# A change to a kernel

A Trainium2 kernel in raw Bass. Each change is traced through the code before it is run; then its result is given, and at the end why.

## The inputs

From the reference program:

~~~python
kernel_name = 'mk_cond_resid_d2_seqx_r8_a81c6f'
~~~

The reference program's inputs, by name, type and shape:

~~~text
x: float32 [128, 32, 128]
cond_8: float32 [128, 8]
L0_cond_skill_gate: float32 [8, 128, 512]
L0_cond_skill_up: float32 [8, 128, 512]
L0_cond_skill_down: float32 [8, 512, 128]
L0_cond_shared_gate: float32 [128, 512]
L0_cond_shared_up: float32 [128, 512]
L0_cond_shared_down: float32 [512, 128]
L1_cond_W_base: float32 [128, 128]
L1_cond_b_base: float32 [128]
L1_cond_As: float32 [8, 16, 128]
L1_cond_Bs: float32 [8, 128, 16]
~~~

## The kernel

This version passes the check below.

~~~python
from contextlib import ExitStack
import numpy as np
import concourse.bass as bass
from concourse import mybir
P = 128
B, S, H, I = 128, 32, 128, 512
E, K = 8, 2
R, LORA_SCALE = 16, 2.0
NUM_MOE_LAYERS = 12
T = 16
N = T * S
TILES = B // T
FIRST = 3
NB = I // P
GU = 2 * I
WC = GU + NB * H
NC = 3
CH = WC // NC
WARM = 10
MARK = 5
SETS = 4
PAIRS = 2
ROWS = {"s": T, "f": T, "h": T // 2, "q": T // 4}
STEPS = {"s": NB, "f": NB, "h": NB // 2, "q": NB // 4}
FULLS, HALVES, QUARTERS = 12, 7, 8
HALF_AT = FULLS * T
QUARTER_AT = HALF_AT + HALVES * T // 2
SLOTS = QUARTER_AT + QUARTERS * T // 4
QUANTA = SLOTS // (T // 4)
ROUTED = "h" "fq" "fh" "fq" "fhq" "fh" "fq" "fh" "fq" "fhq" "fh" "fq" "fq"
UNITS = len(ROUTED)
KINDS = "s" * FIRST + ROUTED + "s" * (TILES - FIRST)
ALL = len(KINDS)
LATE = FIRST + UNITS
BEGIN = [sum(STEPS[k] for k in KINDS[:v]) for v in range(ALL + 1)]
FLOW = [(v, j) for v in range(ALL) for j in range(STEPS[KINDS[v]])]
EARLY = BEGIN[FIRST]
def nth(v):
    return KINDS[:v].count(KINDS[v])
def slot_of(v):
    return {"f": T * nth(v), "h": HALF_AT + T // 2 * nth(v), "q": QUARTER_AT + T // 4 * nth(v)}[KINDS[v]]
def tile_of(v):
    return nth(v)
def split_plan():
    due = []
    for v in range(FIRST, LATE):
        first = BEGIN[v]
        last = {"f": (first - 2, first, first + 1), "h": (first - 2, first - 1, first),
                "q": (first - 2, first - 2, first - 1)}[KINDS[v]]
        due += [(last[c], v, c) for c in range(NC)]
    plan = {}
    room = [1.0] * len(FLOW)
    for last, v, c in sorted(due, reverse=True):
        by_pool = KINDS[v] == "q" and c == NC - 1
        at = last
        while not by_pool and room[at] < 1.0:
            at -= 1
        if not by_pool:
            room[at] -= 1.0
        plan.setdefault(at, []).append((v, c))
    return {at: sorted(chunks) for at, chunks in plan.items()}
SPLITS = split_plan()
FINISH = {BEGIN[v + 1] + (1 if v >= LATE - 2 else 2): v for v in range(ALL - 1)}
C_TRI, C_ONE, C_STEP, C_TRI8, C_CEIL, C_TILE, C_OWN, C_B, C_IOTA, C_ID, C_END = np.cumsum(
    [0, P, P, 7 * E, E * E, E // 2, UNITS, 2 * UNITS, 1, SLOTS, P]).tolist()
C_EARLY = C_IOTA + E
def constants():
    c = np.zeros((P, C_END), np.float32)
    i = np.arange(P)
    c[:, C_TRI:C_ONE] = i[:, None] < i[None, :]
    c[:, C_ID:C_END] = np.eye(P)
    c[:, C_ONE:C_STEP] = 1.0
    c[:, C_IOTA:C_ID] = np.arange(SLOTS)
    c[:, C_B] = i
    full, half, quarter = T * np.arange(E) + 12, T // 2 * np.arange(2 * E) + 4, T // 4 * np.arange(4 * E)
    c[:, C_STEP:C_TRI8] = np.concatenate([full, half, quarter])
    e = np.arange(E)
    c[:, C_TRI8:C_CEIL] = (e[None, :] < e[:, None]).reshape(1, -1)
    c[:, C_CEIL:C_TILE] = 2 * np.arange(E // 2)
    slot = np.array([slot_of(v) for v in range(FIRST, LATE)])
    kind = np.array(list(ROUTED))
    c[:, C_TILE:C_OWN] = slot / T
    at_half = np.where(kind == "f", np.where(slot == HALF_AT - T, slot // 8 + 1, QUANTA), slot // 8)
    c[:, C_OWN:C_B:2] = QUANTA // 2 - 1 - at_half
    c[:, C_OWN + 1:C_B:2] = np.where(kind == "q", QUANTA - 1 - slot // 4, -1)
    return c
def moe_lora_kernel(nc, xT, cond, condT, skill_w, shared_w, lora_w, bias, const, outT):
    f32, f32r = mybir.dt.float32, mybir.dt.float32r
    i32, u32 = mybir.dt.int32, mybir.dt.uint32
    ALU, ACT, AX = mybir.AluOpType, mybir.ActivationFunctionType, mybir.AxisListType
    ENG = mybir.EngineType
    ds = bass.ds
    with ExitStack() as ctx:
        def sb(name, shape, dt=f32):
            return ctx.enter_context(nc.sbuf_tensor(name, shape, dt))
        def raw_and_low(name):
            at = nc.sbuf_base
            low = sb(f"{name}_lo", [P, WC], f32r)
            return nc.alloc_sbuf_tensor_at(f"{name}_raw", [P, WC], f32, offset=at), low
        def bank(name):
            return ctx.enter_context(nc.psum_tensor(name, [P, N], f32))
        def sem(name):
            return ctx.enter_context(nc.semaphore(name))
        acc = sb("acc", [P, B * S])
        x_hl = sb("x_hl", [P, 2, B * S], f32r)
        y = sb("y", [P, SLOTS * S])
        w_hi = [sb(f"w_hi{i}", [P, WC], f32r) for i in range(SETS)]
        w_raw, w_lo = zip(*(raw_and_low(f"w{i}") for i in range(SETS)))
        sh_hi = sb("sh_hi", [P, WC], f32r)
        sh_raw, sh_lo = raw_and_low("sh")
        xg = {k: [sb(f"xg_{k}{i}", [P, 2, ROWS[k] * S], f32r) for i in range(2)] for k in "fhq"}
        g = [sb(f"g{i}", [P, N]) for i in range(NB)]
        a_hi = [sb(f"a_hi{j}", [P, N], f32r) for j in range(NB)]
        a_lo = [sb(f"a_lo{j}", [P, N], f32r) for j in range(NB)]
        lora_raw = sb("lora_raw", [P, 3 * P])
        lora_hi = sb("lora_hi", [P, 3 * P], f32r)
        lora_lo = sb("lora_lo", [P, 3 * P], f32r)
        bias_sb = sb("bias_sb", [P, 1])
        cond_er = sb("cond_er", [P, B])
        pair = [sb(f"pair{i}", [P, N]) for i in range(PAIRS)]
        z_hi, z_lo = [w_hi[i][:, 0:N] for i in range(2)], [w_lo[i][:, 0:N] for i in range(2)]
        h_hi, h_lo = w_hi[2][:, 0:N], w_lo[2][:, 0:N]
        h_last = y[:, 0:N]
        M, O, A = 7 * E * E, 3 * E * E, 2 * E * UNITS
        more = y[:, 0:M].rearrange("p (e t) -> p e t", e=E)
        before = y[:, M:M + O].rearrange("p (k e f) -> p k e f", k=3, e=E)
        own = y[0:1, M + O:M + O + A].rearrange("p (u k e) -> p u k e", k=2, e=E)
        past = y[0:1, M + O + A:M + O + A + UNITS * (3 * E - 1)].rearrange("p (u e) -> p u e", u=UNITS)
        const_sb = sb("const_sb", [P, C_END])
        logits = sb("logits", [P, E])
        negmax = sb("negmax", [P, 2])
        expd = sb("expd", [P, E])
        expsum = sb("expsum", [P, 2])
        gelu_unused = sb("gelu_unused", [P, 1])
        probs = sb("probs", [P, E])
        top = sb("top", [P, 8])
        top_i = sb("top_i", [P, 8], u32)
        top_f = sb("top_f", [P, K])
        hot = sb("hot", [P, K, E])
        chosen = sb("chosen", [P, E])
        topsum = sb("topsum", [P, 2])
        wn = sb("wn", [P, 3, K])
        w_rep = sb("w_rep", [P, 2, K, P], f32r)
        b_rep = sb("b_rep", [P, P], f32r)
        pos_rep = sb("pos_rep", [P, K, P], f32r)
        ident = sb("ident", [P, P], f32r)
        whole = sb("whole", [P, 3, E])
        quanta = sb("quanta", [P, E])
        pairs = sb("pairs", [P, E // 2])
        odd_pairs = sb("odd_pairs", [P, 1])
        past_full = sb("past_full", [P, E])
        less_half = sb("less_half", [P, E])
        to_half = sb("to_half", [P, E])
        to_quarter = sb("to_quarter", [P, E])
        moved_quarter = sb("moved_quarter", [P, E])
        moved = sb("moved", [P, E])
        at_full = sb("at_full", [P, E])
        place_k = sb("place_k", [P, K, E])
        pos = sb("pos", [P, K])
        expert_f = sb("expert_f", [1, UNITS])
        at_slot = sb("at_slot", [P, K, SLOTS], f32r)
        w_slot = sb("w_slot", [P, SLOTS])
        expert_i = sb("expert_i", [1, 32], i32)
        slot_i = sb("slot_i", [1, SLOTS], i32)
        pos_i = sb("pos_i", [1, B, K], i32)
        G = [bank("G0"), bank("G1")]
        U = [bank("U0"), bank("U1")]
        D = [bank("D0"), bank("D1")]
        HB, OB = bank("HB"), bank("OB")
        POS = SLOTS
        def small(k, n=1):
            return D[0][:, k * E:(k + n) * E]
        both, starts, odd_total = small(0), small(1, 3).rearrange("p (k e) -> p k e", k=3), small(4)[:, 0:1]
        rest, after_half, moved_half, place = small(5), small(6), small(7), small(8)
        half_shift, quarter_shift, numbers = small(9), small(10), small(11)
        owner = small(12, 2).rearrange("p (k e) -> p k e", k=2)
        tri = small(E + 8, E).rearrange("p (e f) -> p e f", f=E)
        cond_in, const_in, const_rest_in = sem("cond_in"), sem("const_in"), sem("const_rest_in")
        x0_in, shared_in = sem("x0_in"), [sem(f"shared{k}_in") for k in range(NC)]
        x_in = [sem(f"x{t}_in") for t in range(1, TILES)]
        lora_in, bias_in, cond_er_in = sem("lora_in"), sem("bias_in"), sem("cond_er_in")
        raw_in = [sem(f"raw{i}_in") for i in range(SETS)]
        warm_ready, negmax_ready, exp_done = sem("warm_ready"), sem("negmax_ready"), sem("exp_done")
        chosen_ready, counts_done, pos_ready = sem("chosen_ready"), sem("counts_done"), sem("pos_ready")
        weights_ready, w_rep_done, rep_ready = sem("weights_ready"), sem("w_rep_done"), sem("rep_ready")
        expert_ready, slots_ready = sem("expert_ready"), sem("slots_ready")
        tables_done, tables_ready = sem("tables_done"), sem("tables_ready")
        sh_hi_done, sh_lo_done = sem("sh_hi_done"), [sem(f"sh_lo{k}_done") for k in range(NC)]
        x_hi_done, x0_lo_done, x_lo_done = sem("x_hi_done"), sem("x0_lo_done"), sem("x_lo_done")
        lora_ready, lora_hi_done, lora_split = sem("lora_ready"), sem("lora_hi_done"), sem("lora_split")
        whi_done = [sem(f"whi{c}_done") for c in range(NC)]
        wlo_done = [sem(f"wlo{c}_done") for c in range(NC)]
        quarter_wlo_done = sem("quarter_wlo_done")
        gathered = {k: sem(f"gathered_{k}") for k in "fhq"}
        gate_done, up_done, down_done = sem("gate_done"), sem("up_done"), sem("down_done")
        gelu_done, mul_done = sem("gelu_done"), sem("mul_done")
        ahi_done, alo_done = sem("ahi_done"), sem("alo_done")
        y_done = sem("y_done")
        pair_done, pairs_added = sem("pair_done"), sem("pairs_added")
        zhi_done, zlo_done = sem("zhi_done"), sem("zlo_done")
        h_done, hw_done = sem("h_done"), sem("hw_done")
        hhi_done, hlo_done = sem("hhi_done"), sem("hlo_done")
        o_done, out_ready, stored = sem("o_done"), sem("out_ready"), sem("stored")
        dve_step = sem("dve_step")
        block = ctx.enter_context(nc.Block())
        def cols(t, n=N):
            return slice(t * n, (t + 1) * n)
        def chunk(k):
            return slice(k * CH, (k + 1) * CH)
        def w_set(v):
            return (v - FIRST) % SETS
        def weights(v):
            return (sh_hi, sh_lo) if KINDS[v] == "s" else (w_hi[w_set(v)], w_lo[w_set(v)])
        def before_quarters(v):
            return v - FIRST - KINDS[:v].count("q")
        @block.sync
        def _(sp):
            sp.dma_start(logits[:], cond).then_inc(cond_in, 16)
            def load_shared(k):
                sp.dma_start(sh_raw[:, chunk(k)], shared_w[:, chunk(k)]).then_inc(shared_in[k], 16)
            sp.dma_start(acc[:, 0:N], xT[:, 0:N]).then_inc(x0_in, 16)
            sp.dma_start(const_sb[:, 0:C_EARLY], const[:, 0:C_EARLY]).then_inc(const_in, 16)
            load_shared(1)
            load_shared(2)
            for t in range(1, TILES):
                sp.dma_start(acc[:, cols(t)], xT[:, cols(t)]).then_inc(x_in[t - 1], 16)
            sp.dma_start(const_sb[:, C_EARLY:], const[:, C_EARLY:]).then_inc(const_rest_in, 16)
            def fetch(v):
                if v - SETS >= FIRST:
                    sp.wait_ge(down_done, v - SETS + 1)
                e = sp.value_load(expert_i[0:1, v - FIRST:v - FIRST + 1], min_val=0, max_val=E - 1)
                sp.dma_start(w_raw[w_set(v)][:], skill_w[ds(e, 1)].rearrange("e p c -> p (e c)")
                             ).then_inc(raw_in[w_set(v)], 16)
            sp.wait_ge(expert_ready, 1)
            for v in range(FIRST, FIRST + SETS):
                fetch(v)
            sp.dma_start(lora_raw[:], lora_w).then_inc(lora_in, 16)
            sp.dma_start(bias_sb[:], bias).then_inc(bias_in, 16)
            for r in range(R):
                sp.dma_start(cond_er[r:P:R, :], condT).then_inc(cond_er_in, 16)
            for v in range(FIRST + SETS, LATE):
                fetch(v)
            for t in range(TILES):
                sp.wait_ge(out_ready, t + 1)
                sp.dma_start(outT[:, cols(t)], acc[:, cols(t)]).then_inc(stored, 16)
            sp.wait_ge(stored, 16 * TILES)
        @block.tensor
        def _(pe):
            def product(out, lhs, rhs, start, stop):
                pe.matmul(out, lhs[0], rhs[0], start=start, stop=False)
                pe.matmul(out, lhs[0], rhs[1], start=False, stop=False)
                return pe.matmul(out, lhs[1], rhs[0], start=False, stop=stop)
            def first_product(w, rhs):
                pe.wait_ge(x_hi_done, 1)
                pe.wait_ge(sh_hi_done, 1)
                pe.matmul(G[0][:], w[0][:, 0:P], rhs[0], start=True, stop=False)
                pe.wait_ge(x0_lo_done, 1)
                pe.matmul(G[0][:], w[0][:, 0:P], rhs[1], start=False, stop=False)
                pe.wait_ge(sh_lo_done[0], 1)
                return pe.matmul(G[0][:], w[1][:, 0:P], rhs[0], start=False, stop=True)
            def gate_and_up(q):
                v, j = FLOW[q]
                kind, w = KINDS[v], weights(v)
                blocks, n = NB // STEPS[kind], ROWS[kind] * S
                if kind == "s":
                    rhs = tuple(x_hl[:, k, cols(tile_of(v))] for k in range(2))
                    if j == 0 and 0 < v < FIRST:
                        pe.wait_ge(x_hi_done, v + 1)
                        pe.wait_ge(x_lo_done, v)
                    if v == 0 and j == 2:
                        pe.wait_ge(sh_lo_done[1], 1)
                else:
                    x = xg[kind][nth(v) % 2]
                    rhs = (x[:, 0, :], x[:, 1, :])
                    if j == 0:
                        pe.wait_ge(gathered[kind], nth(v) + 1)
                        pe.wait_ge(wlo_done[0], v - FIRST + 1)
                    if blocks * (j + 1) > NB // 2:
                        pe.wait_ge(wlo_done[1], v - FIRST + 1)
                if q >= 2:
                    pe.wait_ge(gelu_done, q - 1)
                if q == 0:
                    last = first_product(w, rhs)
                else:
                    for i in range(blocks):
                        c = 2 * (blocks * j + i) * P
                        last = product(G[q % 2][:, i * n:(i + 1) * n], (w[0][:, c:c + P], w[1][:, c:c + P]),
                                       rhs, True, True)
                last.then_inc(gate_done, 1)
                if q == 0:
                    count_products()
                if q >= 2:
                    pe.wait_ge(alo_done if q < EARLY + 2 else mul_done, q - 1)
                for i in range(blocks):
                    c = 2 * (blocks * j + i) * P + P
                    last = product(U[q % 2][:, i * n:(i + 1) * n], (w[0][:, c:c + P], w[1][:, c:c + P]),
                                   rhs, True, True)
                last.then_inc(up_done, 1)
            def down(q):
                v, j = FLOW[q]
                kind, w = KINDS[v], weights(v)
                blocks, n = NB // STEPS[kind], ROWS[kind] * S
                if j == 0:
                    if v >= 2:
                        pe.wait_ge(y_done, v - 1)
                    if v == 0:
                        pe.wait_ge(sh_lo_done[2], 1)
                    if v == 1:
                        pe.wait_ge(slots_ready, 1)
                    if kind == "q":
                        pe.wait_ge(quarter_wlo_done, nth(v) + 1)
                    elif kind != "s":
                        pe.wait_ge(wlo_done[2], before_quarters(v) + 1)
                pe.wait_ge(alo_done, q + 1)
                for i in range(blocks):
                    b = blocks * j + i
                    c = slice(GU + b * H, GU + (b + 1) * H)
                    last = product(D[(v + 1) % 2][:, 0:n], (w[0][:, c], w[1][:, c]),
                                   (a_hi[q % NB][:, i * n:(i + 1) * n], a_lo[q % NB][:, i * n:(i + 1) * n]),
                                   start=b == 0, stop=b == NB - 1)
                if j == STEPS[kind] - 1:
                    last.then_inc(down_done, 1)
            lora = [(lora_hi[:, k * P:(k + 1) * P], lora_lo[:, k * P:(k + 1) * P]) for k in range(3)]
            def lora_in_products(t):
                pe.wait_ge(zlo_done, t + 1)
                if t > 0:
                    pe.wait_ge(hlo_done, t)
                z = (z_hi[t % 2], z_lo[t % 2])
                product(HB[:], lora[0], z, True, True).then_inc(h_done, 1)
                if t > 0:
                    pe.wait_ge(out_ready, t)
                product(OB[:], lora[1], z, True, False)
            def lora_out_product(t):
                pe.wait_ge(hlo_done, t + 1)
                product(OB[:], lora[2], (h_hi, h_lo), False, True).then_inc(o_done, 1)
            def count_products():
                pe.wait_ge(const_in, 16)
                pe.wait_ge(chosen_ready, 1)
                pe.matmul(HB[:, 0:E], const_sb[:, C_TRI:C_ONE], chosen[:], start=True, stop=True)
                pe.matmul(HB[:, E:2 * E], const_sb[:, C_ONE:C_STEP], chosen[:], start=True, stop=True
                          ).then_inc(counts_done, 1)
            def table_products():
                pe.wait_ge(slots_ready, 1)
                pe.wait_ge(rep_ready, 1)
                for k in range(K):
                    for part in range(2):
                        pe.matmul(OB[:, 0:SLOTS], w_rep[:, part, k, :], at_slot[:, k, :],
                                  start=k + part == 0, stop=k + part == K)
                for k in range(K):
                    pe.matmul(HB[:, 0:SLOTS], b_rep[:], at_slot[:, k, :], start=k == 0, stop=k == K - 1)
                for k in range(K):
                    last = pe.matmul((HB, OB)[k][:, POS:POS + B], pos_rep[:, k, :], ident[:],
                                     start=True, stop=True)
                last.then_inc(tables_done, 1)
            pe.wait_ge(warm_ready, 1)
            for _ in range(WARM):
                pe.matmul(OB[:, 0:P], g[3][:, 0:P], g[3][:, 0:P], start=True, stop=True)
            for q in range(BEGIN[LATE + 1] + 2):
                gate_and_up(q)
                if q >= 2:
                    down(q - 2)
                if q == BEGIN[1] + 2:
                    table_products()
            pe.wait_ge(lora_split, 1)
            for q in range(BEGIN[LATE + 1] + 2, len(FLOW), 2):
                t = (q - BEGIN[LATE + 1]) // 2 - 1
                gate_and_up(q)
                down(q - 2)
                if t < 6:
                    lora_in_products(t)
                gate_and_up(q + 1)
                down(q - 1)
                if t < 6:
                    lora_out_product(t)
            down(len(FLOW) - 2)
            down(len(FLOW) - 1)
            lora_in_products(6)
            last = acc[:, cols(7)]
            pe.wait_ge(y_done, ALL)
            pe.matmul(G[0][:], lora_raw[:, 0:P], last, start=True, stop=True).then_inc(h_done, 1)
            pe.matmul(U[0][:], lora_raw[:, P:2 * P], last, start=True, stop=False)
            lora_out_product(6)
            pe.wait_ge(hw_done, 8)
            pe.matmul(U[0][:], lora_raw[:, 2 * P:3 * P], h_last, start=False, stop=True).then_inc(o_done, 1)
        @block.scalar
        def _(act):
            act.dma_start(sh_raw[:, chunk(0)], shared_w[:, chunk(0)]).then_inc(shared_in[0], 16)
            act.wait_ge(negmax_ready, 1)
            act.activation(expd[:], logits[:], ACT.Exp, bias=negmax[:, 1:2], scale=1.0,
                           accum_out=expsum[:, 0:1]).then_inc(exp_done, 1)
            def split_x(t):
                act.wait_ge(x0_in if t == 0 else x_in[t - 1], 16)
                act.activation(x_hl[:, 0, cols(t)], acc[:, cols(t)], ACT.Copy).then_inc(x_hi_done, 1)
            split_x(0)
            for k in range(NC):
                act.wait_ge(shared_in[k], 16)
                act.activation(sh_hi[:, chunk(k)], sh_raw[:, chunk(k)], ACT.Copy).then_inc(sh_hi_done, 1)
                if k == 0:
                    act.activation(gelu_unused[:], negmax[:, 1:2], ACT.Gelu_apprx_tanh)
            def split_weights(v, k):
                if k == 0:
                    act.wait_ge(raw_in[w_set(v)], 16 * ((v - FIRST) // SETS) + 16)
                i = w_set(v)
                act.activation(w_hi[i][:, chunk(k)], w_raw[i][:, chunk(k)], ACT.Copy
                               ).then_inc(whi_done[k], 1)
            def gelu(q):
                act.wait_ge(gate_done, q + 1)
                if q >= NB:
                    act.wait_ge(alo_done, q - NB + 1)
                act.activation(g[q % NB][:], G[q % 2][:], ACT.Gelu_apprx_tanh).then_inc(gelu_done, 1)
            def high_part(q):
                act.wait_ge(mul_done, q + 1)
                act.activation(a_hi[q % NB][:], U[q % 2][:] if q < EARLY else g[q % NB][:], ACT.Copy
                               ).then_inc(ahi_done, 1)
            def tables():
                act.wait_ge(tables_done, 1)
                act.activation(slot_i[:], HB[0:1, 0:SLOTS], ACT.Copy, scale=float(S))
                act.activation(pos_i[:, :, 0], HB[0:1, POS:POS + B], ACT.Copy, scale=float(S))
                act.activation(pos_i[:, :, 1], OB[0:1, POS:POS + B], ACT.Copy, scale=float(S)
                               ).then_inc(tables_ready, 1)
            def split_lora():
                act.wait_ge(lora_ready, 1)
                act.activation(lora_hi[:], lora_raw[:], ACT.Copy).then_inc(lora_hi_done, 1)
            def split_z(t):
                act.wait_ge(pairs_added, t + 1)
                if t >= FIRST:
                    act.wait_ge(y_done, t + UNITS + 1)
                if t > 1:
                    act.wait_ge(h_done, t - 1)
                    act.wait_ge(o_done, t - 1)
                act.activation(z_hi[t % 2], acc[:, cols(t)], ACT.Copy).then_inc(zhi_done, 1)
            def split_h(t):
                act.wait_ge(hw_done, t + 1)
                if t > 0:
                    act.wait_ge(o_done, t)
                act.activation(h_hi, HB[:], ACT.Copy).then_inc(hhi_done, 1)
            def output(t, o_bank):
                act.wait_ge(o_done, t + 1)
                act.activation(acc[:, cols(t)], o_bank[:], ACT.Identity, bias=bias_sb[:, 0:1], scale=1.0
                               ).then_inc(out_ready, 1)
            for q in range(EARLY):
                gelu(q)
                for t in (2 * q + 1, 2 * q + 2):
                    if t < TILES:
                        split_x(t)
                if q == BEGIN[1] + 3:
                    tables()
                for v, k in SPLITS.get(q, ()):
                    split_weights(v, k)
                high_part(q)
            for q in range(EARLY, BEGIN[LATE + 1]):
                gelu(q)
                if q > EARLY:
                    high_part(q - 1)
                for v, k in SPLITS.get(q, ()):
                    split_weights(v, k)
                if q == BEGIN[LATE]:
                    split_lora()
            act.wait_ge(bias_in, 16)
            for q in range(BEGIN[LATE + 1], len(FLOW), 2):
                t = (q - BEGIN[LATE + 1]) // 2 - 1
                gelu(q)
                high_part(q - 1)
                if 0 <= t < 6:
                    split_h(t)
                if t == 6:
                    split_z(6)
                gelu(q + 1)
                high_part(q)
                if t < 5:
                    split_z(t + 1)
                if 0 <= t < 6:
                    output(t, OB)
            high_part(len(FLOW) - 1)
            split_h(6)
            output(6, OB)
            output(7, U[0])
        @block.vector
        def _(dve):
            count = [0]
            def step(instruction):
                count[0] += 1
                instruction.then_inc(dve_step, 1)
                return count[0]
            def seen(n):
                dve.wait_ge(dve_step, n)
            dve.memset(g[3][:], 1.0).then_inc(warm_ready, 1)
            dve.wait_ge(cond_in, 16)
            seen(step(dve.reduce_max(negmax[:, 0:1], logits[:], AX.X)))
            dve.tensor_scalar(negmax[:, 1:2], negmax[:, 0:1], -1.0, None, ALU.mult).then_inc(negmax_ready, 1)
            dve.wait_ge(exp_done, 1)
            seen(step(dve.reciprocal(expsum[:, 1:2], expsum[:, 0:1])))
            seen(step(dve.tensor_scalar(probs[:], expd[:], expsum[:, 1:2], None, ALU.mult)))
            seen(step(dve.max(top[:], probs[:])))
            found = step(dve.max_index(top_i[:], top[:], probs[:]))
            summed = step(dve.tensor_tensor(topsum[:, 0:1], top[:, 0:1], top[:, 1:2], ALU.add))
            seen(found)
            index = step(dve.tensor_copy(top_f[:], top_i[:, 0:K]))
            seen(summed)
            inverted = step(dve.reciprocal(topsum[:, 1:2], topsum[:, 0:1]))
            dve.wait_ge(x_hi_done, 1)
            dve.tensor_tensor(x_hl[:, 1, 0:N], acc[:, 0:N], x_hl[:, 0, 0:N].bitcast(f32), ALU.subtract
                              ).then_inc(x0_lo_done, 1)
            dve.wait_ge(sh_hi_done, 1)
            dve.tensor_tensor(sh_lo[:, chunk(0)], sh_raw[:, chunk(0)], sh_hi[:, chunk(0)].bitcast(f32),
                              ALU.subtract).then_inc(sh_lo_done[0], 1)
            dve.wait_ge(const_in, 16)
            seen(index)
            marked = step(dve.tensor_tensor(
                hot[:], const_sb[:, C_IOTA:C_IOTA + E].unsqueeze(1).to_broadcast([P, K, E]),
                top_f[:].unsqueeze(2).to_broadcast([P, K, E]), ALU.is_equal))
            seen(inverted)
            normal = step(dve.tensor_scalar(wn[:, 0, :], top[:, 0:K], topsum[:, 1:2], None, ALU.mult))
            seen(marked)
            dve.tensor_tensor(chosen[:], hot[:, 0, :], hot[:, 1, :], ALU.add).then_inc(chosen_ready, 1)
            seen(normal)
            scale = 1.0 / NUM_MOE_LAYERS
            partly = step(dve.tensor_scalar(wn[:, 1, :], wn[:, 0, :], 1.0 - scale, None, ALU.mult))
            seen(partly)
            dve.scalar_tensor_tensor(wn[:, 2, :], wn[:, 0, :], scale, wn[:, 1, :], ALU.mult, ALU.add
                                     ).then_inc(weights_ready, 1)
            rank, length = HB[:, 0:E], HB[:, E:2 * E]
            full, half, odd = whole[:, 0], whole[:, 1], whole[:, 2]
            start, half_at, odd_at = starts[:, 0], starts[:, 1], starts[:, 2]
            def count_units():
                step(dve.tensor_copy(tri, const_sb[:, C_TRI8:C_CEIL].rearrange("p (e f) -> p e f", f=E)))
                step(dve.tensor_scalar(numbers, const_sb[:, C_IOTA:C_IOTA + E], float(1 - E), None, ALU.add))
                dve.wait_ge(counts_done, 1)
                seen(step(dve.tensor_tensor(
                    more, length.unsqueeze(2).to_broadcast([P, E, 7 * E]),
                    const_sb[:, C_STEP:C_TRI8].unsqueeze(1).to_broadcast([P, E, 7 * E]), ALU.is_gt)))
                step(dve.reduce_sum(full, more[:, :, 0:E], AX.X))
                halved = step(dve.reduce_sum(both, more[:, :, E:3 * E], AX.X))
                counted = step(dve.reduce_sum(quanta[:], more[:, :, 3 * E:7 * E], AX.X))
                seen(halved)
                step(dve.scalar_tensor_tensor(half, full, -2.0, both, ALU.mult, ALU.add))
                step(dve.scalar_tensor_tensor(rest, full, -float(T), rank, ALU.mult, ALU.add))
                seen(counted)
                step(dve.scalar_tensor_tensor(odd, both, -2.0, quanta[:], ALU.mult, ALU.add))
            def order_units():
                seen(count[0])
                step(dve.reduce_sum(odd_total, odd, AX.X))
                seen(step(dve.tensor_tensor(
                    before, tri.unsqueeze(1).to_broadcast([P, 3, E, E]),
                    whole[:].unsqueeze(2).to_broadcast([P, 3, E, E]), ALU.mult)))
                step(dve.reduce_sum(starts, before, AX.X))
                seen(step(dve.tensor_tensor(
                    pairs[:], const_sb[:, C_CEIL:C_TILE], odd_total.to_broadcast([P, E // 2]), ALU.is_lt)))
                seen(step(dve.reduce_sum(odd_pairs[:], pairs[:], AX.X)))
                step(dve.tensor_scalar(half_at, half_at, odd_pairs[:], None, ALU.add))
            def compare_units():
                seen(count[0])
                step(dve.tensor_tensor(
                    own, const_sb[0:1, C_OWN:C_B].rearrange("p (u k) -> p u k", k=2).unsqueeze(3)
                    .to_broadcast([1, UNITS, 2, E]),
                    starts[0:1, 1:3].unsqueeze(1).to_broadcast([1, UNITS, 2, E]), ALU.is_equal))
                step(dve.tensor_tensor(
                    owner[0:1], numbers[0:1].unsqueeze(1).to_broadcast([1, 2, E]), whole[0:1, 1:3], ALU.mult))
                step(dve.tensor_tensor(
                    past[:, :, 0:E - 1], const_sb[0:1, C_TILE:C_OWN].unsqueeze(2).to_broadcast([1, UNITS, E - 1]),
                    start[0:1, 1:E].unsqueeze(1).to_broadcast([1, UNITS, E - 1]), ALU.is_ge))
            def name_experts():
                seen(count[0])
                seen(step(dve.tensor_tensor(
                    past[:, :, E - 1:].rearrange("p u (k e) -> p u k e", k=2), own,
                    owner[0:1].unsqueeze(1).to_broadcast([1, UNITS, 2, E]), ALU.mult)))
                seen(step(dve.reduce_sum(expert_f[:], past, AX.X)))
                dve.tensor_copy(expert_i[:, 0:UNITS], expert_f[:]).then_inc(expert_ready, 1)
            def place_rows():
                seen(count[0])
                fulls = step(dve.tensor_tensor(past_full[:], start, full, ALU.add))
                less = step(dve.tensor_tensor(less_half[:], half_at, half, ALU.subtract))
                step(dve.scalar_tensor_tensor(after_half, half, -float(T // 2), rest, ALU.mult, ALU.add))
                seen(fulls)
                shifted = step(dve.scalar_tensor_tensor(half_shift, past_full[:], 2.0, half_at, ALU.mult, ALU.add))
                seen(less)
                turned = step(dve.scalar_tensor_tensor(quarter_shift, less_half[:], 2.0, odd_at, ALU.mult, ALU.subtract))
                seen(shifted)
                step(dve.tensor_scalar(to_half[:], half_shift, -float(T // 2), float(SLOTS - T // 2),
                                       ALU.mult, ALU.add))
                seen(turned)
                seen(step(dve.tensor_scalar(to_quarter[:], quarter_shift, float(T // 4), float(T // 4),
                                            ALU.mult, ALU.add)))
                step(dve.scalar_tensor_tensor(moved_half, rest, 0.0, to_half[:], ALU.is_ge, ALU.mult))
                seen(step(dve.scalar_tensor_tensor(moved_quarter[:], after_half, 0.0, to_quarter[:],
                                                   ALU.is_ge, ALU.mult)))
                seen(step(dve.tensor_tensor(moved[:], moved_half, moved_quarter[:], ALU.add)))
                seen(step(dve.scalar_tensor_tensor(at_full[:], start, float(T), moved[:], ALU.mult, ALU.add)))
                seen(step(dve.tensor_tensor(place, rank, at_full[:], ALU.add)))
                seen(step(dve.tensor_tensor(
                    place_k[:], hot[:], place.unsqueeze(1).to_broadcast([P, K, E]), ALU.mult)))
                dve.reduce_sum(pos[:], place_k[:], AX.X).then_inc(pos_ready, 1)
            def split_weights(v, k):
                dve.wait_ge(whi_done[k], v - FIRST + 1)
                i = w_set(v)
                dve.tensor_tensor(w_lo[i][:, chunk(k)], w_raw[i][:, chunk(k)],
                                  w_hi[i][:, chunk(k)].bitcast(f32), ALU.subtract).then_inc(wlo_done[k], 1)
            def multiply(q):
                dve.wait_ge(gelu_done, q + 1)
                dve.wait_ge(up_done, q + 1)
                dve.tensor_tensor(U[q % 2][:] if q < EARLY else g[q % NB][:], g[q % NB][:], U[q % 2][:], ALU.mult
                                  ).then_inc(mul_done, 1)
            def low_part(q):
                dve.wait_ge(ahi_done, q + 1)
                dve.tensor_tensor(a_lo[q % NB][:], U[q % 2][:] if q < EARLY else g[q % NB][:],
                                  a_hi[q % NB][:].bitcast(f32), ALU.subtract).then_inc(alo_done, 1)
            def finish(v, added=0):
                dve.wait_ge(down_done, v + 1)
                bank = D[(v + 1) % 2]
                if KINDS[v] == "s":
                    t = cols(tile_of(v))
                    if added:
                        dve.wait_ge(pairs_added, added)
                    dve.tensor_tensor(acc[:, t], bank[:], acc[:, t], ALU.add).then_inc(y_done, 1)
                else:
                    m, slot = ROWS[KINDS[v]], slot_of(v)
                    dve.tensor_tensor(y[:, slot * S:(slot + m) * S].rearrange("p (b s) -> p b s", s=S),
                                      bank[:, 0:m * S].rearrange("p (b s) -> p b s", s=S),
                                      w_slot[:, slot:slot + m].unsqueeze(2).to_broadcast([P, m, S]),
                                      ALU.mult).then_inc(y_done, 1)
            def add_pairs(t, finished=0):
                dve.wait_ge(pair_done, t + 1)
                if finished:
                    dve.wait_ge(y_done, finished)
                dve.tensor_tensor(acc[:, cols(t)], acc[:, cols(t)], pair[t % PAIRS][:], ALU.add
                                  ).then_inc(pairs_added, 1)
            def split_z(t):
                dve.wait_ge(zhi_done, t + 1)
                dve.tensor_tensor(z_lo[t % 2], acc[:, cols(t)], z_hi[t % 2].bitcast(f32), ALU.subtract
                                  ).then_inc(zlo_done, 1)
            def weigh_h(t, h_bank, out):
                dve.wait_ge(h_done, t + 1)
                dve.tensor_tensor(out.rearrange("p (b s) -> p b s", s=S),
                                  h_bank[:].rearrange("p (b s) -> p b s", s=S),
                                  cond_er[:, t * T:(t + 1) * T].unsqueeze(2).to_broadcast([P, T, S]),
                                  ALU.mult).then_inc(hw_done, 1)
            def split_h(t):
                dve.wait_ge(hhi_done, t + 1)
                dve.tensor_tensor(h_lo, HB[:], h_hi.bitcast(f32), ALU.subtract).then_inc(hlo_done, 1)
            def base_product():
                dve.wait_ge(lora_in, 16)
                dve.tensor_tensor(lora_raw[:, P:2 * P], lora_raw[:, P:2 * P], const_sb[:, C_ID:C_END], ALU.add
                                  ).then_inc(lora_ready, 1)
                dve.wait_ge(cond_er_in, 16 * R)
                return step(dve.tensor_scalar(cond_er[:], cond_er[:], LORA_SCALE, None, ALU.mult))
            def split_lora():
                dve.wait_ge(lora_hi_done, 1)
                dve.tensor_tensor(lora_lo[:], lora_raw[:], lora_hi[:].bitcast(f32), ALU.subtract
                                  ).then_inc(lora_split, 1)
            count_units()
            for q in range(EARLY):
                multiply(q)
                if q == 0:
                    order_units()
                elif q == 1:
                    compare_units()
                elif q == 2:
                    name_experts()
                elif q == 3:
                    place_rows()
                for v, k in SPLITS.get(q, ()):
                    split_weights(v, k)
                if q == BEGIN[2] + 1:
                    dve.wait_ge(tables_done, 1)
                    weighed = step(dve.tensor_copy(w_slot[:], OB[:, 0:SLOTS]))
                if q in FINISH:
                    finish(FINISH[q])
                low_part(q)
            seen(weighed)
            for q in range(EARLY, BEGIN[LATE + 1]):
                multiply(q)
                if q > EARLY:
                    low_part(q - 1)
                for v, k in SPLITS.get(q, ()):
                    if not (KINDS[v] == "q" and k == NC - 1):
                        split_weights(v, k)
                if q in FINISH:
                    finish(FINISH[q])
                if q == BEGIN[LATE] - 1:
                    scaled = base_product()
                if q == BEGIN[LATE] + 2:
                    split_lora()
            seen(scaled)
            for q in range(BEGIN[LATE + 1], len(FLOW), 2):
                t = (q - BEGIN[LATE + 1]) // 2 - 1
                multiply(q)
                low_part(q - 1)
                if t == 6:
                    split_z(6)
                elif t >= 0:
                    weigh_h(t, HB, HB[:])
                if t < 7:
                    add_pairs(t + 1, t + 1 + UNITS + 1 if FIRST <= t + 1 < 6 else 0)
                if 0 <= t < 6:
                    split_h(t)
                multiply(q + 1)
                low_part(q)
                if q + 1 in FINISH:
                    finish(FINISH[q + 1], 7 if FINISH[q + 1] == ALL - 2 else 0)
                if t < 5:
                    split_z(t + 1)
            low_part(len(FLOW) - 1)
            finish(ALL - 1, 8)
            weigh_h(6, HB, HB[:])
            split_h(6)
            weigh_h(7, G[0], h_last)
        @block.gpsimd
        def _(pool):
            pool.wait_ge(const_in, 16)
            pool.tensor_copy(b_rep[:], const_sb[:, C_B:C_B + 1].to_broadcast([P, P]))
            def split_shared(k):
                pool.wait_ge(sh_hi_done, k + 1)
                pool.tensor_tensor(sh_lo[:, chunk(k)], sh_raw[:, chunk(k)],
                                   sh_hi[:, chunk(k)].bitcast(f32), ALU.subtract).then_inc(sh_lo_done[k], 1)
            def split_x(t):
                pool.wait_ge(x_hi_done, t + 1)
                pool.tensor_tensor(x_hl[:, 1, cols(t)], acc[:, cols(t)], x_hl[:, 0, cols(t)].bitcast(f32),
                                   ALU.subtract).then_inc(x_lo_done, 1)
            def mark_slots():
                pool.wait_ge(const_rest_in, 16)
                pool.tensor_copy(ident[:], const_sb[:, C_ID:C_END])
                pool.wait_ge(pos_ready, 1)
                for k in range(K):
                    pool.tensor_scalar(at_slot[:, k, :], const_sb[:, C_IOTA:C_ID], pos[:, k:k + 1], None, ALU.is_equal)
                pool.tensor_copy(pos_rep[:], pos[:].unsqueeze(2).to_broadcast([P, K, P])).then_inc(slots_ready, 1)
            split_shared(1)
            split_shared(2)
            pool.wait_ge(weights_ready, 1)
            w_all = wn[:, 2, :].unsqueeze(2).to_broadcast([P, K, P])
            pool.tensor_copy(w_rep[:, 0], w_all).then_inc(w_rep_done, 1)
            pool.wait_ge(w_rep_done, 1)
            pool.tensor_tensor(w_rep[:, 1], w_all, w_rep[:, 0].bitcast(f32), ALU.subtract).then_inc(rep_ready, 1)
            for t in range(1, MARK):
                split_x(t)
            mark_slots()
            for t in range(MARK, TILES):
                split_x(t)
            pool.wait_ge(tables_ready, 1)
            pool.wait_ge(x0_lo_done, 1)
            pool.wait_ge(x_lo_done, TILES - 1)
            def gather(v):
                kind = KINDS[v]
                if nth(v) >= 2:
                    used = [u for u in range(v) if KINDS[u] == kind][-2]
                    pool.wait_ge(up_done, BEGIN[used + 1])
                _, row = nc.values_load_multi_w_load_instructions(
                    slot_i[0:1, slot_of(v):slot_of(v) + ROWS[kind]], engines=[ENG.Pool],
                    min_val=0, max_val=(B - 1) * S,
                    skip_runtime_bounds_check_because="the slots hold 32 times a batch row's number")
                x = xg[kind][nth(v) % 2]
                for i in range(ROWS[kind]):
                    last = pool.tensor_copy(x[:, :, i * S:(i + 1) * S], x_hl[:, :, ds(row[i], S)])
                last.then_inc(gathered[kind], 1)
            def split_down(v):
                i, c = w_set(v), chunk(NC - 1)
                pool.wait_ge(whi_done[NC - 1], v - FIRST + 1)
                pool.tensor_tensor(w_lo[i][:, c], w_raw[i][:, c], w_hi[i][:, c].bitcast(f32),
                                   ALU.subtract).then_inc(quarter_wlo_done, 1)
            gather(FIRST)
            for v in range(FIRST + 1, LATE):
                gather(v)
                if KINDS[v - 1] == "q":
                    split_down(v - 1)
            split_down(LATE - 1)
            def add_rows(t):
                flat = pos_i[:].rearrange("p b k -> p (b k)")
                for h in range(2):
                    _, at = nc.values_load_multi_w_load_instructions(
                        flat[0:1, ds(t * K * T + h * T, T)], engines=[ENG.Pool],
                        min_val=0, max_val=(SLOTS - 1) * S,
                        skip_runtime_bounds_check_because="the positions are 32 times a slot's number")
                    if h == 0 and t == 0:
                        pool.wait_ge(y_done, FIRST + UNITS)
                    if h == 0 and t >= PAIRS:
                        pool.wait_ge(pairs_added, t - PAIRS + 1)
                    for i in range(T // 2):
                        c = (h * T // 2 + i) * S
                        last = pool.tensor_tensor(pair[t % PAIRS][:, c:c + S], y[:, ds(at[2 * i], S)],
                                                  y[:, ds(at[2 * i + 1], S)], ALU.add)
                last.then_inc(pair_done, 1)
            for t in range(TILES):
                add_rows(t)
_OUT = "out_dram"
def kernel(**inputs):
    import concourse.bacc as bacc
    from concourse.bass_utils import run_bass_kernel_spmd
    x = np.asarray(inputs["x"])
    cond = np.asarray(inputs["cond_8"])
    def packed(gate, up, down):
        lead = gate.shape[:-2]
        gate = gate.reshape(*lead, H, NB, 1, P)
        up = up.reshape(*lead, H, NB, 1, P)
        both = np.concatenate([gate, up], axis=-2).reshape(*lead, H, GU)
        down = np.moveaxis(down.reshape(*lead, NB, P, H), -3, -2).reshape(*lead, P, NB * H)
        return np.ascontiguousarray(np.concatenate([both, down], axis=-1))
    a = {n: np.asarray(v) for n, v in inputs.items()}
    arrays = {
        "xT": np.ascontiguousarray(x.reshape(B * S, H).T),
        "cond": np.ascontiguousarray(cond),
        "condT": np.ascontiguousarray(cond.T),
        "skill_w": packed(a["L0_cond_skill_gate"], a["L0_cond_skill_up"], a["L0_cond_skill_down"]),
        "shared_w": packed(a["L0_cond_shared_gate"], a["L0_cond_shared_up"], a["L0_cond_shared_down"]),
        "lora_w": np.ascontiguousarray(np.concatenate([
            a["L1_cond_As"].reshape(E * R, H).T,
            a["L1_cond_W_base"].T,
            a["L1_cond_Bs"].transpose(0, 2, 1).reshape(E * R, H)], axis=1)),
        "bias": np.ascontiguousarray(a["L1_cond_b_base"].reshape(H, 1)),
        "const": constants(),
    }
    nc = bacc.Bacc("TRN2", target_bir_lowering=False, num_devices=1)
    aps = {n: nc.dram_tensor(n, v.shape, mybir.dt.from_np(v.dtype), kind="ExternalInput").ap()
           for n, v in arrays.items()}
    outT = nc.dram_tensor(_OUT, (H, B * S), mybir.dt.float32, kind="ExternalOutput").ap()
    moe_lora_kernel(nc, **aps, outT=outT)
    result = run_bass_kernel_spmd(nc, [arrays], core_ids=[0]).results[0][_OUT]
    return np.ascontiguousarray(np.asarray(result).T).reshape(B, S, H)
~~~

## The check

Each version is built for the chip and then run in the instruction-level simulator with its race detector on. The run must end, and the outputs must be finite and agree with the reference within bounds. A version can fail by a data race, a semaphore race, a deadlock, NaN or inf, wrong values, a read of memory that it has not written, or a refusal by the build. The simulator fills memory that was never written with NaN and refuses most reads of bytes that still belong to an earlier tile. The race detector takes semaphore waits and drains, with what follows from them, as order. Queue order serves between TensorE's matmuls and transposes, except in the row-tile case below; on another engine it does not order a compute instruction's write after an earlier compute instruction's read, whatever the distance. It also counts as data races, when nothing orders them, two engines on one PSUM bank and 32-partition quadrant, reads included; two matmuls from different row tiles of one tiling mode into one bank and quadrant; and two Pool instructions in which different Q7 cores both read or both write the same 16 partitions, the cores being counted from each operand's start partition. A wait on an engine's compute instruction covers its earlier compute instructions. Most reads of SBUF or PSUM bytes last written under another tensor's name are refused, padding included.

## Change 1, to the kernel above

~~~diff
--- before.py
+++ after.py
@@ -51,12 +51,10 @@
     plan = {}
     room = [1.0] * len(FLOW)
     for last, v, c in sorted(due, reverse=True):
-        by_pool = KINDS[v] == "q" and c == NC - 1
         at = last
-        while not by_pool and room[at] < 1.0:
+        while room[at] < 1.0:
             at -= 1
-        if not by_pool:
-            room[at] -= 1.0
+        room[at] -= 1.0
         plan.setdefault(at, []).append((v, c))
     return {at: sorted(chunks) for at, chunks in plan.items()}
 SPLITS = split_plan()
@@ -190,7 +188,6 @@
         lora_ready, lora_hi_done, lora_split = sem("lora_ready"), sem("lora_hi_done"), sem("lora_split")
         whi_done = [sem(f"whi{c}_done") for c in range(NC)]
         wlo_done = [sem(f"wlo{c}_done") for c in range(NC)]
-        quarter_wlo_done = sem("quarter_wlo_done")
         gathered = {k: sem(f"gathered_{k}") for k in "fhq"}
         gate_done, up_done, down_done = sem("gate_done"), sem("up_done"), sem("down_done")
         gelu_done, mul_done = sem("gelu_done"), sem("mul_done")
@@ -211,8 +208,6 @@
             return (v - FIRST) % SETS
         def weights(v):
             return (sh_hi, sh_lo) if KINDS[v] == "s" else (w_hi[w_set(v)], w_lo[w_set(v)])
-        def before_quarters(v):
-            return v - FIRST - KINDS[:v].count("q")
         @block.sync
         def _(sp):
             sp.dma_start(logits[:], cond).then_inc(cond_in, 16)
@@ -307,10 +302,8 @@
                         pe.wait_ge(sh_lo_done[2], 1)
                     if v == 1:
                         pe.wait_ge(slots_ready, 1)
-                    if kind == "q":
-                        pe.wait_ge(quarter_wlo_done, nth(v) + 1)
-                    elif kind != "s":
-                        pe.wait_ge(wlo_done[2], before_quarters(v) + 1)
+                    if kind != "s":
+                        pe.wait_ge(wlo_done[2], v - FIRST + 1)
                 pe.wait_ge(alo_done, q + 1)
                 for i in range(blocks):
                     b = blocks * j + i
@@ -672,8 +665,7 @@
                 if q > EARLY:
                     low_part(q - 1)
                 for v, k in SPLITS.get(q, ()):
-                    if not (KINDS[v] == "q" and k == NC - 1):
-                        split_weights(v, k)
+                    split_weights(v, k)
                 if q in FINISH:
                     finish(FINISH[q])
                 if q == BEGIN[LATE] - 1:
@@ -751,17 +743,8 @@
                 for i in range(ROWS[kind]):
                     last = pool.tensor_copy(x[:, :, i * S:(i + 1) * S], x_hl[:, :, ds(row[i], S)])
                 last.then_inc(gathered[kind], 1)
-            def split_down(v):
-                i, c = w_set(v), chunk(NC - 1)
-                pool.wait_ge(whi_done[NC - 1], v - FIRST + 1)
-                pool.tensor_tensor(w_lo[i][:, c], w_raw[i][:, c], w_hi[i][:, c].bitcast(f32),
-                                   ALU.subtract).then_inc(quarter_wlo_done, 1)
-            gather(FIRST)
-            for v in range(FIRST + 1, LATE):
+            for v in range(FIRST, LATE):
                 gather(v)
-                if KINDS[v - 1] == "q":
-                    split_down(v - 1)
-            split_down(LATE - 1)
             def add_rows(t):
                 flat = pos_i[:].rearrange("p b k -> p (b k)")
                 for h in range(2):
~~~

### Trace

**Step 1, the hunks.**
- `split_plan`: `by_pool` goes. Every chunk, the third of each quarter unit included, now searches for a free step and takes `room[at]`. This alters `SPLITS`, read by ScalarE and VectorE.
- Semaphores: `quarter_wlo_done` is removed.
- `before_quarters` is removed.
- PE `down`: every routed unit waits `wlo_done[2] >= v - FIRST + 1`.
- VectorE routed loop: `split_weights(v, k)` runs for every entry, writing `w_lo[w_set(v)]` and incrementing `wlo_done[k]`.
- Pool: `split_down` and its calls are removed; the loop is plain `gather(v)` from `FIRST`.

**Step 2, the flow numbers.** ROUTED concatenates to 27 units: 12 f, 7 h, 8 q, matching `FULLS, HALVES, QUARTERS`. `FIRST = 3`, `LATE = 30`, `EARLY = BEGIN[3] = 12`. Begins are v3 h 12, v4 f 14, v5 q 18, v6 f 19, v7 h 23, v8 f 25, v9 q 29, v10 f 30, v11 h 34, v12 q 36, v13 f 37, and at the end v26 f 72, v27 q 76, v28 f 77, v29 q 81, v30 at 82. The flow has 102 steps.

**Step 3, the new plan from the top.** `due` has 27 × 3 = 81 entries, taken in falling `(last, v, c)`, each removing one step. v29 has lasts 79, 79, 80: c2 → 80, c1 → 79, c0 → 78. v28 (75, 77, 78): c2 → 77, c1 → 76, c0 → 75. v27 (74, 74, 75): 72, 73, 74. v26 (70, 72, 73): c2 → 71, c1 → 70, c0 → 69. v25 (68, 69, 70): 66, 67, 68. v24 (64, 66, 67): c2 → 65, c1 → 64, c0 → 63. v23 (63, 63, 64): 60, 61, 62. v22 (61, 62, 63): 57, 58, 59. The cursor stays at or below each `last`, so no step is left free.

**Step 4, the middle.** v21 lands at 54, 55, 56; v20 at 51, 52, 53; v19 at 48, 49, 50; v18 at 45, 46, 47; v17 at 42, 43, 44; v16 at 39, 40, 41; v15 at 36, 37, 38; v14 at 33, 34, 35; v13 at 30, 31, 32; v12 at 27, 28, 29. Each last is at or above its place: v14 has 39, 40, 41, v12 has 34, 34, 35. The packing remains gapless.

**Step 5, the bottom.** v11 at 24, 25, 26; v10 at 21, 22, 23; v9 at 18, 19, 20; v8 at 15, 16, 17; v7 at 12, 13, 14; v6 at 9, 10, 11; v5 at 6, 7, 8; v4 at 3, 4, 5; v3 at 0, 1, 2. Count check: 81 chunks on steps 80 down to 0 is exactly 81, so `at` never turns negative. Hence `SPLITS[0] = [(3, 0)]`, `SPLITS[1] = [(3, 1)]`, `SPLITS[2] = [(3, 2)]`. With pool chunks outside the room, 73 chunks packed from 79 would reach down to 7, so the old plan's first split sat several steps later.

**Step 6, is step 0 too early for ScalarE?** ScalarE's first loop at q = 0 runs `gelu(0)`, `split_x(1)`, `split_x(2)`, then `split_weights(3, 0)`, then `high_part(0)`. The split has k = 0, so it executes `act.wait_ge(raw_in[w_set(v)], 16 * ((v - FIRST) // SETS) + 16)`, which is `raw_in[0] >= 16`. The only increments of `raw_in[0]` come from `fetch` on the sync queue. `fetch(3)` stands after `sp.wait_ge(expert_ready, 1)`.

**Step 7, who raises `expert_ready`?** Only the last line of `name_experts`: `dve.tensor_copy(expert_i[:, 0:UNITS], expert_f[:]).then_inc(expert_ready, 1)`. VectorE calls it under `elif q == 2`. Before that, its stream holds at q = 0: `multiply(0)`, `order_units()`, `split_weights(3, 0)`, `low_part(0)`. The split waits `whi_done[0] >= 1`, and `low_part(0)` waits `ahi_done >= 1`.

`whi_done[0]` is first raised by ScalarE's activation in `split_weights(3, 0)`, which stands behind the `raw_in[0]` wait. `ahi_done` is raised only by `high_part`, placed after that wait as well. The chain is: ScalarE waits for the v3 weights, SP waits for `expert_ready`, VectorE must pass q = 0 and q = 1 to raise it, and VectorE waits for `whi_done[0]` from ScalarE. ScalarE and VectorE queues are strict FIFO according to the Trainium skill's PSUM page, so nothing later in either stream overtakes. The cycle is closed, with no timing dependence.

**Step 9, does the cycle get reached?** `gelu(0)` needs `gate_done >= 1`, from `first_product`, which needs `x_hi_done`, `sh_hi_done`, `x0_lo_done` and `sh_lo_done[0]`; all are raised in the preludes. `split_x(1)` and `split_x(2)` need only input DMAs. `count_units` needs `counts_done`, from PE's `count_products` after q = 0. `multiply(0)` needs `gelu_done` and `up_done` at 1, both reachable. Every engine therefore arrives at its wait.

**Step 10, the remaining places.** In the routed part, `wlo_done[2]` is raised once per unit by VectorE in v order, since the plan holds c2 entries at 2, 5, 8, ... 80; PE's count `v - FIRST + 1` agrees. No line still names `quarter_wlo_done` or `before_quarters`. Pool loses `split_down` with its wait on `whi_done[2]`; `gather` reads only `x_hl` and `slot_i`, so it needs no part of that wait. The VectorE subtract's operands match the existing chunk splits. Semaphore counts and operand legality show no second fault.

**Step 11, weighing.** The certain fault is the four-party ring formed at q = 0: `raw_in[0]` awaited by ScalarE before `expert_ready` can be raised by VectorE at q = 2. It holds on every schedule and precedes any use of a routed weight. The forecast is that the run stops with ScalarE, SP, VectorE, and behind them PE and Pool, waiting for ever.

Verdict before the run: it deadlocks (chance of passing: 2 in 100).

### Result

The version deadlocked.

~~~text
DeadlockException: Deadlock detected!
simulate(): machine quiescent with 34 timeline(s) still parked — deadlock:
  core 0 I-2376: parked on SemWait { wait: SyncWait { sync_type: semaphore, id: 117, ant_name: Some("raw0_in"), wait_mode: sem_ge_imm, wait_value: Some(16), wait_reg: None }, receive_overhead_ns: 8 }
  core 0 I-3130: parked on SemWait { wait: SyncWait { sync_type: semaphore, id: 144, ant_name: Some("whi0_done"), wait_mode: sem_ge_imm, wait_value: Some(1), wait_reg: None }, receive_overhead_ns: 7 }
[cut]
~~~

## Trying a fix

Steps 6 to 8 found this ring: `raw0_in` at 16 is ScalarE's wait, `whi0_done` at 1 VectorE's; the message is cut after them. A repair must keep the first split behind `name_experts`; sparing quarter thirds their room does so and leaves them on VectorE.

~~~diff
--- before.py
+++ after.py
@@ -52,8 +52,10 @@
     room = [1.0] * len(FLOW)
     for last, v, c in sorted(due, reverse=True):
+        shares_step = KINDS[v] == "q" and c == NC - 1
         at = last
-        while room[at] < 1.0:
+        while not shares_step and room[at] < 1.0:
             at -= 1
-        room[at] -= 1.0
+        if not shares_step:
+            room[at] -= 1.0
         plan.setdefault(at, []).append((v, c))
     return {at: sorted(chunks) for at, chunks in plan.items()}
~~~

The plan's first split returns to step 7, after `expert_ready` is raised at step 2. The risk is the order of third chunks, since one count now serves all units. Quarter thirds fall at 17, 28, 35, 46, 57, 64, 75 and 80; their successors' thirds come at the same step, sorted later, or after it. ScalarE and VectorE use one order, and `wlo_done[2]` reaches PE before `down_done` frees the set. No second fault is visible. Chance of passing: 95 in 100.

The patched version passed the check.

The run confirms that the ring is gone and that one `wlo_done[2]` count serves all units; the patched version was not run on a chip. The patch cures the fault. It gives up one part of the change, the room taken by quarter units' third chunks: these again share a step with another chunk wherever the plan has one there. The Pool split and its semaphore stay removed. No other place needs mending.

## Why change 1 failed

The rule is that a split may not stand, in its engine's stream, before work that its own weight load waits for, directly or through other engines. `fetch(v)` waits for `expert_ready`, and from the fifth routed unit on also for `down_done` at `v - SETS + 1`.

The failing plan broke the second condition too (not run). Its v7 starts at 12, and `fetch(7)` waits for `down_done` >= 4. That needs v3's last down product, hence `high_part(13)`, which stands later in ScalarE's stream. The patched plan starts v7 at 18, after `high_part(13)`, so it clears both rings.

The original kernel was protected by leaving eight chunks out of the room, so its first split was at step 7. A chip would hang too: the Trainium skill's PSUM page makes the ScalarE and VectorE queues strict FIFO, and the cycle does not depend on timing.

The trace in hindsight. Steps 3 to 8 decided it: the gapless packing down to step 0, then the ring through `raw_in[0]`, `expert_ready` and `whi_done[0]`. The counts of 81 chunks and of 73 reaching step 7 hold on recount.

Step 10 is false in "show no second fault". The plan of step 5 has v7 at 12, 13, 14, while `fetch(7)` waits `down_done` >= 4. Unit v3 ends at q = 13, and `high_part(13)` comes after ScalarE's split at 12, so a second ring stands behind the first (not run).

Step 9 places `count_products` "after q = 0". The call stands inside `gate_and_up(0)`, after the gate product and before the up products, which does not change the outcome.

Step 11 miscounts in "four-party ring": the ring has three engines, ScalarE, SP and VectorE, while PE and Pool only wait behind it.

The two printed waits settle that ScalarE and VectorE reach their waits at q = 0; the other parked waits are in the cut part.

To carry over. When a backward-packing schedule is given more work, recompute its earliest placement and compare it with the step that produces the data each item waits for, and with the step that frees its buffer.
